# A change to a kernel

A Trainium2 kernel in raw Bass. Each change is traced through the code before it is run; then its result is given, and at the end why.

## The inputs

From the reference program:

~~~python
kernel_name = 'mk_decoder_preln_d1_seqx_r4_0ad0e3'
~~~

The reference program's inputs, by name, type and shape:

~~~text
x: float32 [8, 512, 256]
ctx_512: float32 [8, 512, 128]
L0_attn_W_qkv: float32 [768, 256]
L0_attn_b_qkv: float32 [768]
L0_attn_W_out: float32 [256, 256]
L0_attn_b_out: float32 [256]
L0_xattn_Wk: float32 [256, 256]
L0_xattn_bk: float32 [256]
L0_xattn_Wq: float32 [256, 256]
L0_xattn_bq: float32 [256]
L0_xattn_Wv: float32 [256, 256]
L0_xattn_bv: float32 [256]
L0_xattn_Wck: float32 [128, 256]
L0_xattn_bck: float32 [256]
L0_xattn_Wcq: float32 [256, 256]
L0_xattn_bcq: float32 [256]
L0_xattn_Wcv: float32 [128, 256]
L0_xattn_bcv: float32 [256]
L0_xattn_Wp: float32 [256, 256]
L0_xattn_bp: float32 [256]
L0_ffn_Wg: float32 [256, 16]
L0_ffn_w1: float32 [16, 256, 1024]
L0_ffn_w2: float32 [16, 1024, 256]
~~~

## The kernel

This version passes the check below. Parts that the changes do not touch are left out, as marked.

~~~python
from contextlib import ExitStack
import numpy as np
import concourse.bass as bass
from concourse import mybir
F32 = mybir.dt.float32
F16 = mybir.dt.float16
BF16 = mybir.dt.bfloat16
U32 = mybir.dt.uint32
ALU = mybir.AluOpType
ACT = mybir.ActivationFunctionType
AX_X = mybir.AxisListType.X
P = 128
NB, T, D, DC = 8, 512, 256, 128
H, HD = 16, 16
TT = T // P
FT = D // P
GH = 4
# ... lines 18 to 22 left out
E, CAP, F = 16, NB * T // 16, 1024
FF = F // P
PART = 64
STACK = 3 * HD
MROWS = STACK + 2
PAIRS = H // 2
S_BANKS = ((1, 2), (0, 1), (2, 0)) * 10 + ((1, 2), (1, 0))
WSCALE = 16.0
MSCALE = 1024.0
# ... lines 32 to 42 left out
class Body:
    def __init__(self, kind, prev, nxt, nx2, n, dn=0, route=False):
        self.kind, self.prev, self.nxt, self.nx2, self.route = kind, prev, nxt, nx2, route
# ... lines 46 to 49 left out
        self.ln_steps = (2, 4, 5, 6) if kind else (2, 3, 4, 5)
        self.route_steps = (11, 14, 16, 17) if kind else (12, 13, 14, 15)
        self.chain_slots = (22, 23, 24, 25, 26) if kind else (22, 23, 23, 25, 25)
        self.recip_slot, self.norm_slot = (7, 9) if kind else (5, 6)
        self.load_slots = ((2, 3, 6, 7, 8, 9, 10, 11) if nxt == "A" else (1, 2, 3, 6, 7, 8, 9, 10)) if kind else (2, 2, 3, 3, 4, 4, 5, 5)
# ... lines 55 to 61 stand in the diff
            else self.base[sem] + k
    def batch(self, ahead=0):
        n = self.n + ahead
        if n < NB:
            return n + self.dn * self.i if self.dn else n
        b = (n - NB) // 2
        return b + (self.dn // 2) * self.i if self.dn else b
    def counts(self):
# ... lines 70 to 86 left out
        ln = int(self.nx2 in ("A", "B"))
        rt = int(self.route)
        c["bn_done"] = c["ln_var"] = c["ln_rstd"] = c["ln_out"] = ln + rt
        c["ln_step"] = 3 * (ln + rt)
        c["x_bias"] = ln
        c["xT_out"] = c["xT_lo"] = 2 * ln
        c["ctx_in"] = 16 * int(self.nx2 == "C")
        c["ctxT_out"] = c["ctxT_lo"] = int(self.nx2 == "C")
# ... lines 95 to 101 stand in the diff
        c["v_out"] = 4 if prep else 0
        c["x_out"] = 2 if self.fin else 0
        c["zT_out"] = 2 * rt
        c["route_dve"] = ROUTE_STEPS * rt
# ... lines 106 to 110 left out
    def av(self, t):
        kind = self.kind if t >= 3 else self.prev
# ... lines 113 to 116 left out
        first = q_from(kind, unit % 8 // 2)
# ... lines 118 to 120 left out
        return sum(self.av(i) is not None for i in range(t + 1))
    def jobs(self):
        out = []
        if self.nxt:
            out += [(0 if self.kind else 2, "v", 0), (2 if self.kind else 4, "v", 1), (29, "negmax", 0)]
        if self.kind:
# ... lines 127 to 133 stand in the diff
            out += [(7, "ctxT", 0), (9, "proj", 0), (11, "proj", 1), (14, "proj", 2), (17, "proj", 3)]
        if self.fin:
            out += [(25 if self.nx2 == "A" else 24, "out", 0), (28, "out", 1)] if self.kind else [(8, "out", 0), (9, "out", 1)]
        if self.route:
            out += [(19, "zT", 0), (20, "zT", 1), (22, "logits", 0), (25, "count", 0)]
# ... lines 139 to 146 stand in the diff
            return "negmax_rows", (j if j else 4) if self.kind else 1
        return {"xT": ("xT_lo", j + 1), "ctxT": ("ctxT_lo", 1), "zT": ("zT_out", j + 1), "v": ("v_out", 2 * j + 2),
                "out": ("x_out", j + 1), "logits": ("route_dve", 2),
                "count": ("route_dve", 12)}[name]
# ... lines 151 to 153 left out
def plan():
    blocks = [
# ... lines 156 to 161 left out
        (1, [Body("B", "A", "C", "B", 8)]),
        (1, [Body("C", "B", "B", "C", 9)]),
        (1, [b for n in range(10, 22, 2) for b in (Body("B", "C", "C", "B", n), Body("C", "B", "B", "C", n + 1, route=True))]),
        (1, [Body("B", "C", "C", None, 22)]),
        (1, [Body("C", "B", None, None, 23, route=True)]),
# ... lines 167 to 172 stand in the diff
            for s, k in b.counts().items():
                b.base[s] = total.get(s, 0) + cycle.get(s, 0)
# ... lines 175 to 191 left out
def need(eng, sem, value):
    if not isinstance(value, int) or value > 0:
        eng.wait_ge(sem, value)
def build(nc, a):
    blocks, total = plan()
    ctx = ExitStack()
    with ctx:
        def sb(name, shape, dt):
            return ctx.enter_context(nc.sbuf_tensor(name, shape, dt))
        def sem(name):
            return ctx.enter_context(nc.semaphore(name))
# ... lines 203 to 206 left out
        psS = ctx.enter_context(nc.psum_tensor("psS", [P, RING_S, T], F32))
        psK = ctx.enter_context(nc.psum_tensor("psK", [P, RING_K, T], F32))
        psO = ctx.enter_context(nc.psum_tensor("psO", [P, T], F32))
        psM = ctx.enter_context(nc.psum_tensor("psM", [P, T], F32))
        X = sb("X", [P, NB, TT * D], F32)
        stack = sb("stack", [P, 2, 2, PAIRS * T], F16)
        spare = sb("spare", [P, 8192], F32)
        probs = sb("probs", [P, P_RING, 2, T], F32)
        V = sb("V", [P, 2, TT, H * 2 * HD], F32)
        parts = sb("parts", [P, 2, FT, 2, T], F16)
        xn = sb("xn", [P, TT, D], F32)
        xT = sb("xT", [P, 2, FT, T], F16)
        U = sb("U", [P, 2, T], F32)
# ... lines 220 to 229 left out
        shared = sb("shared", [P, 3072 + 1536], F32)
        rope_cs = shared[:, 0:1024].rearrange("p (s t) -> p s t", s=2)
# ... lines 232 to 237 stand in the diff
        ctxT = shared[:, 1536:2048].bitcast(F16).rearrange("p (a t) -> p a t", a=2)
        zT = shared[:, 2048:3072].rearrange("p (f t) -> p f t", f=FT)
# ... lines 240 to 265 left out
        raw_qkv = raw[:, 0:1536].rearrange("p (k n) -> p k n", k=FT)
# ... lines 267 to 274 left out
        zeros = spare[:, 0:2048]
        mconst = spare[0:2, 2048:2048 + PAIRS * T // 2].bitcast(F16)
# ... lines 277 to 287 left out
        psH = [psS[:, 0, :], psS[:, 1, :], psS[:, 2, :], psK[:, 0, :]]
        psY = [psK[:, 1, :], psK[:, 2, :]]
        psR = [psO[:, :], psM[:, :]]
# ... lines 291 to 298 stand in the diff
                                            for n in ("ew1_in", "ew2_in", "rows_in"))
        rowsT_done, rows_hi, rows_lo, hid_done, hid_hi, hid_lo, y_done, y_out, w1_hi, w1_lo, w2_hi, w2_lo = (
            sem(n) for n in ("rowsT_done", "rows_hi", "rows_lo", "hid_done", "hid_hi", "hid_lo", "y_done", "y_out",
                             "w1_hi", "w1_lo", "w2_hi", "w2_lo"))
        back_in, put_done = ([sem(f"{n}_{c}") for c in range(2)] for n in ("back_in", "put_done"))
# ... lines 304 to 312 left out
        def product(out, left, right, ks):
            steps = [(k, x, y) for k in ks for x, y in products]
            for k, x, y in steps:
                mm = nc.tensor.matmul(out, left(x, k), right(y, k), start=(k, x, y) == steps[0], stop=(k, x, y) == steps[-1])
            return mm
        def stack_of(parity, q_or_k):
            return stack[:, parity, q_or_k, :].rearrange("p (h t) -> p h t", h=PAIRS)
# ... lines 320 to 328 stand in the diff
            return t // 8 - 1 if b.kind and t > 2 and t % 8 == 2 else None
        def expert_hi(act, e, c, loaded, which):
# ... lines 331 to 338 left out
        block = ctx.enter_context(nc.Block())
        @block.sync
# ... lines 341 to 357 stand in the diff
                    sp.dma_start(raw_x[:, j, :, :], a[name].rearrange("(k p) n -> p k n", p=P)).then_inc(w_in, 16)
                sp.dma_start(raw_c[:, 0, :], a["L0_xattn_Wck"]).then_inc(w_in, 16)
                sp.dma_start(raw_c[:, 1, :], a["L0_xattn_Wcv"]).then_inc(w_in, 16)
                sp.dma_start(raw_p, a["L0_xattn_Wp"].rearrange("(k p) n -> p k n", p=P)).then_inc(w_in, 16)
                sp.dma_start(wg[:, :, :], a["L0_ffn_Wg"].rearrange("(k p) n -> p k n", p=P)).then_inc(w_in, 16)
            rows_flat, back_flat = (d.rearrange("(p r) d -> p (r d)", p=P) for d in (rows_dram, back_dram))
            def clear(k):
                dst = rows_flat if k < 16 else back_flat
                n = 512 if k < 32 else 64
                sp.dma_start(dst[:, 512 * (k % 16 if k < 32 else 16):][:, 0:n], zeros[:, 0:n]).then_inc(rows_zero, 16)
            for b in stretches(sp, blocks):
# ... lines 369 to 380 stand in the diff
                            for hh in range(2):
                                sp.dma_start(stack[PART * hh + STACK:PART * hh + MROWS, par, 1, :], mconst).then_inc(stack_set, 16)
                    if b.route and t == 14:
                        need(sp, s["x_out"], b.at("x_out", 2 if b.fin else 0))
                        gb = b.batch(-1) if b.kind is None else b.batch(-2)
                        sp.dma_start(a["out"][bass.ds(gb, 1)].rearrange("o (t p) d -> p (o t) d", p=P),
                                     X[:, bass.ds(gb, 1), :].rearrange("p o (t d) -> p (o t) d", t=TT)).then_inc(s["x_stored"], 16)
                    if t == 0 and b.nx2 == "C":
                        need(sp, s["ctxT_out"], b.at("ctxT_out"))
                        if b.n == 7:
                            sp.wait_ge(s["lo_out"], b.at("lo_out"))
                        sp.dma_start(ctx_sb, a["ctx"][bass.ds(b.batch(2), 1)].rearrange("o (t p) c -> p (o t) c", p=P)
                                     ).then_inc(s["ctx_in"], 16)
                    for slot, name, g in jobs:
                        if name == "negmax" and t == slot:
                            sp.wait_ge(s["negmax_rows"], b.at("negmax_rows", g if b.kind and g else (4 if b.kind else 1)))
                            for part in range(2):
                                sp.dma_start(stack_of(b.parity if g else np_, 0)[STACK + part::PART, 2 * g:2 * g + 2, :],
# ... lines 399 to 408 stand in the diff
                        mine = t > 2
                        k = (1 if b.prev else 0) + g + 1 if mine else 1
# ... lines 411 to 413 left out
                        for ft in range(FT):
                            sp.dma_start(packed[2 * HD * g:2 * HD * (g + 1), ft, :],
                                         U[PART * ft + HD:PART * ft + 3 * HD, g % 2, :]).then_inc(s[f"packed_{g % 2}"], 16)
                            sp.dma_start(sums[PART * ft + HD * g:PART * ft + HD * (g + 1), :],
                                         U[PART * ft:PART * (ft + 1):3 * HD, g % 2, :]).then_inc(s[f"packed_{g % 2}"], 16)
# ... lines 419 to 436 left out
                    for slot, name, j in jobs:
# ... lines 438 to 444 stand in the diff
                                             parts[:, qk, ft, half, :]).then_inc(s["parts_stored"], 16)
# ... lines 446 to 478 left out
        def _(pe):
# ... lines 480 to 482 left out
            def keep_last(b, name, j):
# ... lines 484 to 489 left out
                if (name, j) == ("zT", 0):
# ... lines 491 to 493 left out
            def spare_bank(b, t):
# ... lines 495 to 506 stand in the diff
                for t in range(SLOTS):
                    av = b.av(t)
                    if av:
                        prev, unit, q0, q1, first = av
# ... lines 511 to 518 left out
                        for i in range(GH):
                            mm = nc.tensor.matmul(psO[32 * i:32 * i + 32, q0:q1], v_of(par)[:, kt, 2 * g + i % 2 + PAIRS * (i // 2), :],
# ... lines 521 to 554 left out
                    def exponents():
# ... lines 556 to 565 left out
                        for hh in range(2):
                            rows = slice(PART * hh, PART * hh + MROWS)
                            mm = nc.tensor.matmul(psK[:, banks[hh], q0:T], stack_of(b.parity, 1)[rows, hp, kt * P:(kt + 1) * P],
# ... lines 569 to 572 left out
                        if b.kind == "B":
# ... lines 574 to 577 left out
                            for hh in range(2):
                                rows = slice(PART * hh, PART * (hh + 1))
                                mm = nc.tensor.matmul(psK[:, banks[hh], q0:q0 + P], unit_b[rows, :], mask_k[rows, :], start=False,
                                                      stop=True, skip_group_check=True)
                                mm.then_inc(s["scores_k"], 1)
# ... lines 583 to 586 left out
                    for idx, (slot, name, j) in enumerate(jobs):
                        if slot != t:
                            continue
# ... lines 590 to 596 stand in the diff
                            route = name == "zT"
                            ln_no = int(b.nx2 in ("A", "B")) + 1 if route else 1
                            pe.wait_ge(s["ln_out"], b.at("ln_out", ln_no))
                            for tt in range(TT):
                                mm = nc.tensor.transpose(bank[:, tt * P:(tt + 1) * P], xn[:, tt, j * P:(j + 1) * P], ident)
                        elif name == "ctxT":
                            pe.wait_ge(s["ctx_in"], b.at("ctx_in", 16))
                            for tt in range(TT):
                                mm = nc.tensor.transpose(psM[:, tt * P:(tt + 1) * P], ctx_sb[:, tt, :], ident)
                        elif name == "proj":
                            ft, qk = j // 2, j % 2
                            if j == 0 and b.nx2 != "C":
                                pe.wait_ge(s["xT_lo"], b.at("xT_lo", 2))
                                if b.n < 0:
                                    pe.wait_ge(w_lo, 1)
                            if b.nx2 == "C" and qk == 1:
                                pe.wait_ge(s["ctxT_lo"], b.at("ctxT_lo", 1))
                                mm = product(psM[:, :], lambda x, k: wc[:, 0, x, ft * P:(ft + 1) * P],
                                             lambda y, k: ctxT[:, y, :], range(1))
                            else:
                                def w(x, k):
# ... lines 618 to 624 stand in the diff
                                out = psM[:, i * D:(i + 1) * D]
                                if b.nxt == "C":
                                    mm = product(out, lambda x, k: ctxT[:, x, tt * P:(tt + 1) * P], lambda y, k: wc[:, 1, y, :],
                                                 range(1))
                                    continue
                                mm = product(out, lambda x, k: xT[:, x, k, tt * P:(tt + 1) * P],
                                             lambda y, k: wqkv[:, y, k, 2 * D:3 * D] if b.nxt == "A" else wx[:, 2, y, k, :],
                                             range(FT))
                        elif name == "negmax":
# ... lines 634 to 636 left out
                            mm = nc.tensor.transpose(psM[0:TT * GH, 0:P], negmax[:, g % 2, :], ident)
                        elif name == "out":
                            pe.wait_ge(s["attn_out"], b.at("attn_out", FT if b.n == 24 else 1))
                            w = wo1 if b.fin == "A" else wp
                            for i in range(2):
                                tt = 2 * j + i
                                mm = product(bank[:, i * D:(i + 1) * D], lambda x, k: attn[:, x, k, tt * P:(tt + 1) * P],
                                             lambda y, k: w[:, y, k, :], range(FT))
                        elif name == "logits":
                            pe.wait_ge(s["zT_out"], b.at("zT_out", 2))
                            pe.wait_ge(w_in, 16 * 9)
                            for tt in range(TT):
                                for k in range(FT):
                                    mm = nc.tensor.matmul(psM[:, tt * E:(tt + 1) * E], zT[:, k, tt * P:(tt + 1) * P],
# ... lines 651 to 676 left out
            def hidden(e, c):
                pe.wait_ge(w1_lo, e + 1)
                pe.wait_ge(rows_lo, e + 1)
                for f2 in range(FF // 2):
                    need(pe, hid_lo, e * 4 + f2 - 3)
                    for i in range(2):
                        f = 2 * f2 + i
                        mm = product(psH[f2][:, i * CAP:(i + 1) * CAP], lambda x, k: w1_parts[c][:, x, k, f * P:(f + 1) * P],
                                     lambda y, k: rowsT[c][:, y, k, :], range(FT))
                    mm.then_inc(hid_done, 1)
            def output(e, c, free):
# ... lines 688 to 690 left out
                for st in range(2):
                    mm = product(psY[c][:, st * D:(st + 1) * D], lambda x, f: hT[c][:, x, f, st * P:(st + 1) * P],
# ... lines 693 to 711 left out
            output(E - 2, 0, E - 3)
            output(E - 1, 1, E - 2)
# ... lines 714 to 725 stand in the diff
                if b.n == 0:
# ... lines 727 to 733 stand in the diff
                    if b.n == 24 and t == b.attn_slot:
                        for ft in range(FT):
                            act.wait_ge(s["attn_sum"], b.at("attn_sum", ft + 1))
                            nc.scalar.copy(attn[:, 0, ft, :], recipB[:, ft, :]).then_inc(s["attn_hi"], 1)
                    elif b.fin and t == b.attn_slot:
                        act.wait_ge(*((s["attn_mul"], b.at("attn_mul", 1)) if b.fin == "A" else
                                      (s["attn_sum"], b.at("attn_sum", 1))))
                        need(act, s["x_out"], b.at("x_out"))
                        nc.scalar.copy(attn[:, 0, :, :], recipB[:, :, :]).then_inc(s["attn_hi"], 1)
# ... lines 743 to 769 left out
                    for idx, (slot, name, j) in enumerate(jobs):
                        if slot == t and name in ("xT", "zT", "ctxT", "proj", "negmax"):
                            act.wait_ge(s["jobs_done"], b.at("jobs_done", idx + 1))
                            if name == "xT":
                                need(act, s["v_out"], b.at("v_out"))
                                nc.scalar.copy(xT[:, 0, j, :], psM[:, :]).then_inc(s["xT_out"], 1)
                            elif name == "zT":
                                nc.scalar.copy(zT[:, j, :], job_bank(b, name, j)).then_inc(s["zT_out"], 1)
                            elif name == "ctxT":
                                nc.scalar.copy(ctxT[:, 0, :], psM[:, :]).then_inc(s["ctxT_out"], 1)
                            elif name == "proj":
# ... lines 781 to 788 stand in the diff
                                        need(act, s["parts_stored"], b.at("parts_stored"))
                                    nc.scalar.activation(parts[:, qk, ft, 0, :], psM[:, :], ACT.Identity, bias=bias
                                                         ).then_inc(s["hi_out"], 1)
                            else:
# ... lines 793 to 795 left out
                                nc.scalar.mul(mrows[:, 0, :], psM[0:TT * GH, 0:P], 1.0 / MSCALE).then_inc(s["negmax_hi"], 1)
                        if name == "proj" and b.nx2 == "A" and t == slot + (5 if b.n < 0 else 7):
# ... lines 798 to 804 stand in the diff
            def rows_high(e, c):
                act.wait_ge(rowsT_done, e + 1)
                need(act, hid_done, e * 4 - 4)
                nc.scalar.copy(rowsT[c][:, 0, :, :], psR[c].rearrange("p (m s) -> p m s", m=FT)).then_inc(rows_hi, 1)
# ... lines 809 to 814 left out
            def step(e, c, loaded, ahead=True):
# ... lines 816 to 834 left out
        def _(dve):
# ... lines 836 to 847 left out
            def layernorm(b, batch, t, steps, k):
                if t in steps[0:2]:
                    for tt in (0, 1) if t == steps[0] else (2, 3):
                        o = nc.vector.bn_stats(stats[:, tt, :], X[:, bass.ds(batch, 1), tt * D:(tt + 1) * D].rearrange("p o d -> p (o d)"))
                if t == steps[1]:
                    o.then_inc(s["bn_done"], 1)
                    need(dve, s["bn_done"], b.at("bn_done", k))
                    mean_e, ss_e, mean_o, ss_o = (stats[:, :, c] for c in (1, 2, 4, 5))
                    nc.vector.tensor_tensor(lnt[:, 0, :], mean_e, mean_o, ALU.add)
                    nc.vector.tensor_tensor(lnt[:, 1, :], mean_e, mean_o, ALU.subtract)
                    nc.vector.tensor_tensor(lnt[:, 2, :], ss_e, ss_o, ALU.add).then_inc(s["ln_step"], 1)
                    dve.wait_ge(s["ln_step"], b.at("ln_step", 3 * k - 2))
                    nc.vector.tensor_tensor(lnt[:, 3, :], lnt[:, 1, :], lnt[:, 1, :], ALU.mult).then_inc(s["ln_step"], 1)
                    nc.vector.tensor_scalar(lnt[:, 5, :], lnt[:, 0, :], 0.5, None, ALU.mult)
                    dve.wait_ge(s["ln_step"], b.at("ln_step", 3 * k - 1))
                    nc.vector.scalar_tensor_tensor(out=lnt[:, 4, :], in0=lnt[:, 3, :], scalar=D / 4.0, in1=lnt[:, 2, :],
                                                   op0=ALU.mult, op1=ALU.add).then_inc(s["ln_step"], 1)
                    dve.wait_ge(s["ln_step"], b.at("ln_step", 3 * k))
                    nc.vector.tensor_scalar(lnt[:, 6, :], lnt[:, 4, :], 1.0 / D, LN_EPS, ALU.mult, ALU.add
                                            ).then_inc(s["ln_var"], 1)
                if t in steps[2:4]:
                    dve.wait_ge(s["ln_rstd"], b.at("ln_rstd", k))
                    need(dve, s["scattered"], b.at("scattered"))
                    need(dve, s["xT_out"], b.at("xT_out", 2 * (k - 1)))
                    for tt in (0, 1) if t == steps[2] else (2, 3):
                        o = nc.vector.tensor_scalar(xn[:, tt, :], X[:, bass.ds(batch, 1), tt * D:(tt + 1) * D].rearrange("p o d -> p (o d)"),
                                                    lnt[:, 5, tt:tt + 1], rstd[:, tt:tt + 1], ALU.subtract, ALU.mult)
                if t == steps[3]:
                    o.then_inc(s["ln_out"], 1)
            for b in stretches(dve, blocks):
# ... lines 878 to 880 left out
                for t in range(SLOTS):
# ... lines 882 to 903 left out
                    if b.n == 24 and t == 5:
# ... lines 905 to 911 left out
                        for ft in range(FT):
                            nc.vector.tensor_tensor(recipB[:, ft, :], attn_b[:, ft, :], recipB[:, ft, :], ALU.add
                                                    ).then_inc(s["attn_sum"], 1)
                        for ft in range(FT):
                            dve.wait_ge(s["attn_hi"], b.at("attn_hi", ft + 1))
                            nc.vector.tensor_tensor(attn[:, 1, ft, :], recipB[:, ft, :], attn[:, 0, ft, :], ALU.subtract
# ... lines 918 to 932 stand in the diff
                        lo, hi = slice(0, PART), slice(PART, P)
# ... lines 934 to 943 left out
                        nc.vector.memset(mask_q[hi, hi], NEG).then_inc(cst_set, 1)
# ... lines 945 to 961 stand in the diff
                            continue
                        done = b.at("jobs_done", idx + 1)
                        if name == "proj" and b.nx2 != "A":
                            ft, qk = j // 2, j % 2
                            dve.wait_ge(s["hi_out"], b.at("hi_out", j + 1))
                            nc.vector.scalar_tensor_tensor(
                                out=parts[:, qk, ft, 1, :], in0=psM[:, :],
                                scalar=bias_qk[:, 2 * "ABC".index(b.nx2) + qk, ft:ft + 1], in1=parts[:, qk, ft, 0, :],
                                op0=ALU.add, op1=ALU.subtract).then_inc(s["lo_out"], 1)
# ... lines 971 to 1071 left out
            def step(e, c, loaded, put):
# ... lines 1073 to 1081 left out
            with dve.Fori(0, E // 2 - 2) as i:
                step(i * 2 + 3, 1, i * 16 + 32, i * 32 + 32)
                step(i * 2 + 4, 0, i * 16 + 32, i * 32 + 32)
            relu_low(E - 1, 1)
            for c in range(2):
                result(E - 2 + c, c, 16 * (E // 2), 16 * (E - 2))
# ... lines 1088 to 1097 stand in the diff
            for b in stretches(pool, blocks):
# ... lines 1099 to 1106 stand in the diff
                        need(pool, s["ln_out"], b.at("ln_out", 1))
                        xs = X[:, bass.ds(b.batch(2), 1), :].rearrange("p o (t d) -> p (o t) d", t=TT)
                        bo = bias_o[:, 0 if b.nx2 == "A" else 1, None, :].to_broadcast([P, TT, D])
                        nc.gpsimd.tensor_tensor(xs, xs, bo, ALU.add).then_inc(s["x_bias"], 1)
                    if t == b.norm_slot and b.prev and b.kind:
# ... lines 1112 to 1114 left out
                        nc.gpsimd.tensor_tensor(attn_b if b.prev == "B" else recipB[:, :, :], packed[:, :, :],
                                                recipB[:, :, :], ALU.mult).then_inc(s["attn_mul"], 1)
                        if b.prev == "C":
                            pool.wait_ge(s["attn_mul"], b.at("attn_mul", 1))
                            nc.gpsimd.tensor_tensor(recipB[:, :, :], attn_b, recipB[:, :, :], ALU.add
                                                    ).then_inc(s["attn_sum"], 1)
                    if b.fin and b.kind and t == b.attn_slot + 1:
                        pool.wait_ge(s["attn_hi"], b.at("attn_hi", 1))
# ... lines 1123 to 1145 stand in the diff
                    if b.route and t == 15:
                        need(pool, s["back_scattered"], b.at("back_scattered"))
                        need(pool, s["x_out"], b.at("x_out", 2 if b.fin else 0))
                        gb = b.batch(-1) if b.kind is None else b.batch(-2)
                        nc.gpsimd.tensor_copy(back[:, :, 0:D], X[:, bass.ds(gb, 1), :].rearrange("p o (t d) -> p (o t) d", t=TT)
                                              ).then_inc(s["back_set"], 1)
                    if b.route and t == b.scatter_slots[0]:
                        pool.wait_ge(s["index_out"], b.at("index_out", 1))
                        nc.gpsimd.tensor_tensor(back[:, :, D], rs[:, 3, :], gate_scale[:, :], ALU.mult).then_inc(s["gate_set"], 1)
# ... lines 1155 to 1191 left out
    before = (i[:, None] < i[None, :]).astype(np.float32)
# ... lines 1193 to 1199 left out
    rope = np.stack([np.cos(freqs)[:, col].T, np.sin(freqs)[:, col].T * np.where(i % 2, 1, -1)[:, None]]).astype(np.float32)
# ... lines 1201 to 1207 left out
    consts, rope = _constants()
# ... lines 1209 to 1224 left out
~~~

## The check

Each version is built for the chip and then run in the instruction-level simulator with its race detector on. The run must end, and the outputs must be finite and agree with the reference within bounds. A version can fail by a data race, a semaphore race, a deadlock, NaN or inf, wrong values, a read of memory that it has not written, or a refusal by the build. The simulator fills memory that was never written with NaN and refuses most reads of bytes that still belong to an earlier tile. The race detector takes semaphore waits and drains, with what follows from them, as order. Queue order serves between TensorE's matmuls and transposes, except in the row-tile case below; on another engine it does not order a compute instruction's write after an earlier compute instruction's read, whatever the distance. It also counts as data races, when nothing orders them, two engines on one PSUM bank and 32-partition quadrant, reads included; two matmuls from different row tiles of one tiling mode into one bank and quadrant; and two Pool instructions in which different Q7 cores both read or both write the same 16 partitions, the cores being counted from each operand's start partition. A wait on an engine's compute instruction covers its earlier compute instructions. Most reads of SBUF or PSUM bytes last written under another tensor's name are refused, padding included.

## Change 1, to the kernel above

~~~diff
--- before.py
+++ after.py
@@ -55,7 +55,7 @@
         self.warm_job = WARM_JOB.get(kind, {})
         self.warm_end = WARM_END.get(kind if route else (kind or "") + (nx2 or ""), {})
         self.warm_rows = {16: 3} if kind == "B" else {0: 3}
-        self.n, self.dn = n, dn
+        self.n, self.dn, self.ahead = n, dn, None
         self.base, self.stride, self.i = {}, {}, 0
     def at(self, sem, k=0):
         return self.base[sem] + self.i * self.stride.get(sem, 0) + k if self.stride.get(sem, 0) \
@@ -95,7 +95,9 @@
         rope = 4 * int(self.nx2 == "A")
         for s in ("rope_in", "rope_cos", "rope_sin", "rope_out"):
             c[s] = rope
-        c["swap_in_0"] = c["swap_in_1"] = 16 * rope
+        c["swap_in_0"] = c["swap_in_1"] = 16 * rope if self.n >= 0 else 0
+        for j in range(4):
+            c[f"first_swap_{j}"] = 32 if self.n < 0 else 0
         c["hi_out"] = c["lo_out"] = 4 if self.nx2 else 0
         c["parts_stored"] = 128 if self.nx2 else 0
         c["stack_in"] = 16 * len(LOADS) if prep else 0
@@ -127,7 +129,7 @@
             out += [(5, "negmax", 1), (13, "negmax", 2), (21, "negmax", 3)]
         if self.nx2 == "A":
             out += [(6 if self.n < 0 else 7, "xT", 0), (7 if self.n < 0 else 9, "xT", 1)]
-            out += [({-2: 9, -1: 17}[self.n] + 2 * j if self.n < 0 else 11 + 4 * j, "proj", j) for j in range(4)]
+            out += [(9 + 2 * j if self.n < 0 else 11 + 4 * j, "proj", j) for j in range(4)]
         if self.nx2 == "B":
             out += [(8, "xT", 0), (10, "xT", 1), (14, "proj", 0), (16, "proj", 1), (18, "proj", 2), (22, "proj", 3)]
         if self.nx2 == "C":
@@ -139,8 +141,10 @@
         return sorted(out, key=lambda j: j[0])
     def freed(self, idx):
         if idx < 0:
-            return ("rope_in" if self.n < 0 else "negmax_rows" if self.kind else "route_dve"), 0
+            return ("jobs_done" if self.n == -2 else "rope_in" if self.n < 0 else "negmax_rows" if self.kind else "route_dve"), 0
         _, name, j = self.jobs()[idx]
+        if name == "proj" and self.n < 0:
+            return "rope_in", 1
         if name == "proj":
             return ("rope_in" if self.nx2 == "A" else "lo_out"), j + 1
         if name == "negmax":
@@ -167,6 +171,8 @@
         (1, [Body(None, "C", None, None, 24, route=True)]),
     ]
     total = {}
+    for (_, (first,)), (_, (second,)) in (blocks[0:2],):
+        first.ahead = second
     for times, bodies in blocks:
         cycle = {}
         for b in bodies:
@@ -232,6 +238,8 @@
         rope_x = shared[:, 1024:2048].rearrange("p (s t) -> p s t", s=2)
         rope_s = shared[:, 2048:3072].rearrange("p (s t) -> p s t", s=2)
         rope_c = xn[:, :, :].rearrange("p (s k) d -> p s (k d)", s=2)
+        first_x = spare[:, 4096:6144].rearrange("p (s t) -> p s t", s=4)
+        first_s = spare[:, 6144:8192].rearrange("p (s t) -> p s t", s=4)
         wqkv = shared[:, 3072:4608].bitcast(F16).rearrange("p (a k n) -> p a k n", a=2, k=FT)
         attn_b = shared[:, 0:1024].rearrange("p (f t) -> p f t", f=FT)
         ctx_sb = shared[:, 1024:1536].rearrange("p (t c) -> p t c", t=TT)
@@ -291,8 +299,9 @@
         back_sb = [probs[:, c, :, :].rearrange("p h t -> p (h t)")[:, 0:2 * (D + 2)].rearrange("p (s d) -> p s d", s=2)
                    for c in range(2)]
         s = {name: sem(name) for name in total}
-        x0_in, x1_in, x_in, w_in, wqkv_in, bias_in, cst_in, w_hi, w_lo = (
-            sem(n) for n in ("x0_in", "x1_in", "x_in", "w_in", "wqkv_in", "bias_in", "cst_in", "w_hi", "w_lo"))
+        later_x = [sem(f"x{n}_in") for n in range(2, NB)]
+        x0_in, x1_in, w_in, raw_in, wqkv_in, bias_in, cst_in, w_hi, w_lo = (
+            sem(n) for n in ("x0_in", "x1_in", "w_in", "raw_in", "wqkv_in", "bias_in", "cst_in", "w_hi", "w_lo"))
         rows_zero, spare_set, stack_set, cst_set, v_ones, misc_set = (
             sem(n) for n in ("rows_zero", "spare_set", "stack_set", "cst_set", "v_ones", "misc_set"))
         ew1_in, ew2_in, rows_in = ([sem(f"{n}_{c}") for c in range(2)]
@@ -320,9 +329,17 @@
         def v_of(parity):
             return V[:, parity, :, :].rearrange("p k (h c) -> p k h c", h=H)
         def job_bank(b, name, j):
+            if b.n < 0 and name == "proj" and j:
+                return psK[:, j - 1, :]
             if b.n == 24 and name in ("out", "zT"):
                 return {("out", 0): psM[:, :], ("out", 1): psK[:, 0, :], ("zT", 0): psK[:, 1, :], ("zT", 1): psK[:, 2, :]}[name, j]
             return psM[:, :]
+        def rope_bufs(b, j):
+            if b.n < 0:
+                return first_x[:, j, :], first_s[:, j, :], U[:, j % 2, :]
+            return rope_x[:, j % 2, :], rope_s[:, j % 2, :], rope_c[:, j % 2, :]
+        def swapped(b, j):
+            return (f"first_swap_{j}", 32) if b.n < 0 else (f"swap_in_{j % 2}", 32 * (j // 2 + 1))
         def evacuated(b, t):
             if t == 2 and b.prev:
                 return NG - 1
@@ -341,17 +358,16 @@
         def _(sp):
             sp.dma_start(X[:, 0, :].rearrange("p (t d) -> p t d", t=TT),
                          a["x"][0].rearrange("(t p) d -> p t d", p=P)).then_inc(x0_in, 16)
-            sp.dma_start(raw_qkv, a["W_qkv_T"].rearrange("(k p) n -> p k n", p=P)).then_inc(wqkv_in, 16)
+            sp.dma_start(raw_qkv, a["W_qkv_T"].rearrange("(k p) n -> p k n", p=P)).then_inc(raw_in, 16)
+            sp.dma_start(X[:, 1, :].rearrange("p (t d) -> p t d", t=TT),
+                         a["x"][1].rearrange("(t p) d -> p t d", p=P)).then_inc(x1_in, 16)
             for j, src in enumerate((a["L0_attn_b_out"], a["L0_xattn_bp"])):
                 sp.dma_start(bias_o[:, j, :], src.rearrange("(o n) -> o n", o=1).to_broadcast([P, D])).then_inc(bias_in, 16)
             for j, src in enumerate((a["L0_attn_b_qkv"][2 * D:3 * D], a["L0_xattn_bv"], a["L0_xattn_bcv"])):
                 sp.dma_start(bias_v[:, j, :], src.rearrange("(o n) -> o n", o=1).to_broadcast([P, D])).then_inc(bias_in, 16)
-            sp.dma_start(X[:, 1, :].rearrange("p (t d) -> p t d", t=TT),
-                         a["x"][1].rearrange("(t p) d -> p t d", p=P)).then_inc(x1_in, 16)
-            def load_rest():
-                for n in range(2, NB):
-                    sp.dma_start(X[:, n, :].rearrange("p (t d) -> p t d", t=TT),
-                                 a["x"][n].rearrange("(t p) d -> p t d", p=P)).then_inc(x_in, 16)
+            def load_x(n):
+                sp.dma_start(X[:, n, :].rearrange("p (t d) -> p t d", t=TT),
+                             a["x"][n].rearrange("(t p) d -> p t d", p=P)).then_inc(later_x[n - 2], 16)
             def load_weights():
                 sp.dma_start(raw_o, a["W_out_T"].rearrange("(k p) n -> p k n", p=P)).then_inc(w_in, 16)
                 for j, name in enumerate(("L0_xattn_Wq", "L0_xattn_Wk", "L0_xattn_Wv", "L0_xattn_Wcq")):
@@ -369,12 +385,13 @@
                 np_ = 1 - b.parity
                 jobs = b.jobs()
                 for t in range(SLOTS):
-                    if b.n == -1 and t == 0:
+                    if b.n == -2 and t == 0:
                         load_weights()
                     if b.n == 0 and t == 0:
                         sp.wait_ge(w_lo, 5)
-                    if b.n == -1 and t == 3:
-                        load_rest()
+                    for n, at, slot in ((2, -1, 17), (3, -1, 18), (4, 0, 12), (5, 0, 23), (6, 1, 12), (7, 1, 23)):
+                        if (b.n, t) == (at, slot):
+                            load_x(n)
                     if b.n == -1 and t == 4:
                         sp.wait_ge(spare_set, 2)
                         for par in range(2):
@@ -399,10 +416,11 @@
                                              mrows[:, part, :]).then_inc(s[f"negmax_in_{g % 2}"], 16)
                     for slot, name, j in jobs:
                         if name == "proj" and b.nx2 == "A" and t == slot:
-                            need(sp, s["lo_out"], b.at("lo_out", j - 1))
+                            need(sp, s["lo_out"], b.at("lo_out", j - (3 if b.n < 0 else 1)))
                             sp.wait_ge(s["rope_in"], b.at("rope_in", j + 1))
+                            rx, rs_, _ = rope_bufs(b, j)
                             for o in range(2):
-                                sp.dma_start(rope_s[o::2, j % 2, :], rope_x[1 - o::2, j % 2, :]).then_inc(s[f"swap_in_{j % 2}"], 16)
+                                sp.dma_start(rs_[o::2, :], rx[1 - o::2, :]).then_inc(s[swapped(b, j)[0]], 16)
                     ago = {2: 0, 16: 6, 24: 6, 30: 4}.get(t)
                     g = evacuated(b, t - ago) if ago is not None else None
                     if g is not None:
@@ -438,7 +456,7 @@
                         if name != "proj":
                             continue
                         ft, qk = j // 2, j % 2
-                        if t == (slot + 6 if b.n < 0 else (22, 25, 30, 31)[j] if b.nx2 == "A" else slot + 2):
+                        if t == (slot + 7 if b.n < 0 else (22, 25, 30, 31)[j] if b.nx2 == "A" else slot + 2):
                             sp.wait_ge(s["lo_out"], b.at("lo_out", j + 1))
                             for half in range(2):
                                 sp.dma_start(parts_dram[b.parity, qk, ft, 1 - half if qk else half].rearrange("d (h t) -> h d t", h=PAIRS),
@@ -495,12 +513,13 @@
                 need(pe, s["exp_done"], b.at("exp_done", 2 * t))
                 return psK[:, 3 - sum(S_BANKS[t]), :]
             pe.wait_ge(cst_in, 16)
-            pe.wait_ge(wqkv_in, 16 * 8)
             for b in stretches(pe, blocks):
                 np_ = 1 - b.parity
                 if b.n == -1:
                     pe.wait_ge(cst_set, 15)
+                    pe.wait_ge(s["rope_in"], b.at("rope_in"))
                 if b.n == 0:
+                    pe.wait_ge(s["rope_in"], b.at("rope_in"))
                     pe.wait_ge(v_ones, 2)
                     pe.wait_ge(w_lo, 5)
                 jobs = b.jobs()
@@ -590,7 +609,7 @@
                         if b.n == 24:
                             keep_last(b, name, j)
                         freed = b.freed(idx - 1)
-                        if b.n != 24 or (name, j) not in (("out", 1), ("zT", 1)):
+                        if not (b.n < 0 and name == "proj" and j) and (b.n != 24 or (name, j) not in (("out", 1), ("zT", 1))):
                             need(pe, s[freed[0]], b.at(*freed))
                         bank = job_bank(b, name, j)
                         if name == "xT" or name == "zT":
@@ -618,7 +637,7 @@
                                     if b.nx2 == "A":
                                         return wqkv[:, x, k, qk * D + ft * P:qk * D + (ft + 1) * P]
                                     return wx[:, 3 if b.nx2 == "C" else qk, x, k, ft * P:(ft + 1) * P]
-                                mm = product(psM[:, :], w, lambda y, k: xT[:, y, k, :], range(FT))
+                                mm = product(bank, w, lambda y, k: xT[:, y, k, :], range(FT))
                         elif name == "v":
                             for i in range(2):
                                 tt = 2 * j + i
@@ -714,12 +733,13 @@
         @block.scalar
         def _(act):
             act.dma_start(consts[:, :], a["consts"]).then_inc(cst_in, 16)
-            act.dma_start(rope_cs, a["rope"].rearrange("s p t -> p s t")).then_inc(wqkv_in, 16)
             for j, name in enumerate(("A_bq", "A_bk", "L0_xattn_bq", "L0_xattn_bk", "L0_xattn_bcq", "L0_xattn_bck")):
                 src = a["L0_attn_b_qkv"][D * j:D * (j + 1)] if j < 2 else a[name]
                 with nc.allow_non_contiguous_dma("a bias per feature, once"):
                     act.dma_start(bias_qk[:, j, :], src.rearrange("(f p) -> p f", p=P)).then_inc(wqkv_in, 16)
-            act.wait_ge(wqkv_in, 16 * 8)
+                if j == 1:
+                    act.dma_start(rope_cs, a["rope"].rearrange("s p t -> p s t")).then_inc(wqkv_in, 16)
+            act.wait_ge(raw_in, 16)
             nc.scalar.mul(to_split[0][0][0], to_split[0][0][1], WSCALE).then_inc(w_hi, 1)
             for b in stretches(act, blocks):
                 np_ = 1 - b.parity
@@ -727,7 +747,9 @@
                     act.wait_ge(w_lo, 5)
                 jobs = b.jobs()
                 for t in range(SLOTS):
-                    if b.n == -1 and t == 9:
+                    if b.n == -2 and t == 9:
+                        act.wait_ge(wqkv_in, 16 * 7)
+                    if b.n == -1 and t == 17:
                         act.wait_ge(w_in, 16 * 9)
                         for dst, src in to_split[1][0:4]:
                             nc.scalar.mul(dst, src, WSCALE).then_inc(w_hi, 1)
@@ -781,8 +803,8 @@
                                 ft, qk = j // 2, j % 2
                                 bias = bias_qk[:, 2 * "ABC".index(b.nx2) + qk, ft:ft + 1]
                                 if b.nx2 == "A":
-                                    need(act, s["rope_out"], b.at("rope_out", j - 1))
-                                    nc.scalar.activation(rope_x[:, j % 2, :], psM[:, :], ACT.Identity, bias=bias,
+                                    need(act, s["rope_out"], b.at("rope_out", j - (3 if b.n < 0 else 1)))
+                                    nc.scalar.activation(rope_bufs(b, j)[0], job_bank(b, name, j), ACT.Identity, bias=bias,
                                                          scale=1.0 / WSCALE).then_inc(s["rope_in"], 1)
                                 else:
                                     if j == 0:
@@ -798,7 +820,7 @@
                             act.wait_ge(s["rope_out"], b.at("rope_out", j + 1))
                             if j == 0:
                                 need(act, s["parts_stored"], b.at("parts_stored"))
-                            nc.scalar.copy(parts[:, j % 2, j // 2, 0, :], rope_s[:, j % 2, :]).then_inc(s["hi_out"], 1)
+                            nc.scalar.copy(parts[:, j % 2, j // 2, 0, :], rope_bufs(b, j)[1]).then_inc(s["hi_out"], 1)
                         if name == "logits" and slot == t:
                             act.wait_ge(s["route_dve"], b.at("route_dve", 2))
                             nc.scalar.activation(rt[:, 1, :], rt[:, 0, :], ACT.Exp).then_inc(s["route_exp"], 1)
@@ -918,15 +940,19 @@
                                                     ).then_inc(s["attn_out"], 1)
                         for which in range(2):
                             expert_lo(1, 1, which)
-                    if ln and t in b.ln_steps:
+                    if ln and t in b.ln_steps and b.n != -1:
                         if b.nx2 == "A" and t == b.ln_steps[0]:
                             if b.n < 0:
-                                dve.wait_ge(*((x0_in, 16) if b.n == -2 else (x1_in, 16)))
-                            elif b.n == 0:
-                                dve.wait_ge(x_in, 16 * (NB - 2))
+                                dve.wait_ge(x0_in, 16)
+                            else:
+                                dve.wait_ge(later_x[b.n], 16)
                         layernorm(b, b.batch(2), t, b.ln_steps, 1)
                     if b.n == -2 and t == 7:
                         split_low(*to_split[0], 1)
+                    if b.n == -2 and t == 8:
+                        dve.wait_ge(x1_in, 16)
+                        for step in b.ahead.ln_steps:
+                            layernorm(b.ahead, b.ahead.batch(2), step, b.ahead.ln_steps, 1)
                         dve.wait_ge(cst_in, 16)
                         nc.vector.tensor_copy(ident_h[:, :], ident).then_inc(cst_set, 1)
                         nc.vector.tensor_copy(tri, consts[:, 3 * P:4 * P]).then_inc(cst_set, 1)
@@ -945,17 +971,31 @@
                         nc.vector.tensor_copy(mask_k[hi, hi], consts[hi, 2 * P + PART:3 * P]).then_inc(cst_set, 1)
                         nc.vector.memset(mask_k[:, lo], NEG).then_inc(cst_set, 1)
                         nc.vector.memset(ones_bf[:, :], 1.0).then_inc(cst_set, 1)
-                    if b.n == -1 and t == 9:
+                    if b.n == -1 and t == 17:
                         nc.vector.tensor_scalar(bias_qk[:, 2:6, :], bias_qk[:, 2:6, :], WSCALE, None, ALU.mult)
                         for o in range(4):
                             split_low(to_split[1][o], to_split[1][4 + o], o + 2)
                     if b.n == -1 and t == 0:
-                        dve.wait_ge(wqkv_in, 16 * 8)
+                        dve.wait_ge(wqkv_in, 16 * 7)
                         dve.wait_ge(bias_in, 16 * 5)
-                    if b.n == -2 and t == 25:
+                    if b.n == -2 and t == 9:
                         for c in (0, 3 * HD):
                             nc.vector.memset(V[:, :, :, :].rearrange("p a k (h c) -> p (a k h) c", h=PAIRS)[:, :, c:c + HD], 1.0
                                              ).then_inc(v_ones, 1)
+                    for slot, name, j in jobs:
+                        if name == "proj" and b.n == -2 and t == slot + 2:
+                            rx, rs_, rc = rope_bufs(b, j)
+                            if j == 0:
+                                dve.wait_ge(wqkv_in, 16 * 7)
+                            dve.wait_ge(s[swapped(b, j)[0]], b.at(*swapped(b, j)))
+                            nc.vector.tensor_tensor(rs_, rs_, rope_cs[:, 1, :], ALU.mult).then_inc(s["rope_sin"], 1)
+                            dve.wait_ge(s["rope_cos"], b.at("rope_cos", j + 1))
+                            dve.wait_ge(s["rope_sin"], b.at("rope_sin", j + 1))
+                            nc.vector.tensor_tensor(rs_, rs_, rc, ALU.add).then_inc(s["rope_out"], 1)
+                        if name == "proj" and b.n == -2 and t == slot + 5:
+                            dve.wait_ge(s["hi_out"], b.at("hi_out", j + 1))
+                            nc.vector.tensor_tensor(parts[:, j % 2, j // 2, 1, :], rope_bufs(b, j)[1], parts[:, j % 2, j // 2, 0, :],
+                                                    ALU.subtract).then_inc(s["lo_out"], 1)
                     for idx, (slot, name, j) in enumerate(jobs):
                         behind = int(b.kind is not None and name in ("proj", "xT", "ctxT", "v"))
                         if slot + behind != t:
@@ -1088,10 +1128,10 @@
         @block.gpsimd
         def _(pool):
             pool.wait_ge(misc_set, 2)
-            pool.wait_ge(wqkv_in, 16 * 8)
-            nc.gpsimd.memset(zeros, 0.0).then_inc(spare_set, 1)
-            pair = float(np.array([MSCALE, MSCALE], np.float16).view(np.float32)[0])
-            nc.gpsimd.memset(mconst.bitcast(F32), pair).then_inc(spare_set, 1)
+            def constants():
+                nc.gpsimd.memset(zeros, 0.0).then_inc(spare_set, 1)
+                pair = float(np.array([MSCALE, MSCALE], np.float16).view(np.float32)[0])
+                nc.gpsimd.memset(mconst.bitcast(F32), pair).then_inc(spare_set, 1)
             def rstd_of(b, k):
                 need(pool, s["ln_var"], b.at("ln_var", k))
                 nc.gpsimd.tensor_tensor(rstd[:, :], lnt[:, 6, :], minus_half[:, :], ALU.pow).then_inc(s["ln_rstd"], 1)
@@ -1099,8 +1139,13 @@
                 jobs = b.jobs()
                 ln = int(b.nx2 in ("A", "B"))
                 for t in range(SLOTS):
-                    if ln and t == b.ln_steps[1]:
+                    if ln and t == b.ln_steps[1] and b.n != -1:
                         rstd_of(b, 1)
+                    if b.n == -2 and t == b.ln_steps[1]:
+                        constants()
+                    if b.n == -2 and t == 8:
+                        rstd_of(b.ahead, 1)
+                        pool.wait_ge(wqkv_in, 16 * 7)
                     if ln and t == b.ln_steps[3] + 1:
                         if b.n == -2:
                             pool.wait_ge(bias_in, 16 * 5)
@@ -1123,23 +1168,31 @@
                         nc.gpsimd.tensor_tensor(attn[:, 1, :, :], recipB[:, :, :], attn[:, 0, :, :], ALU.subtract
                                                 ).then_inc(s["attn_out"], 1)
                     for slot, name, j in jobs:
-                        if name == "proj" and b.nx2 == "A":
+                        if name == "proj" and b.n == -2 and t == slot + 1:
+                            pool.wait_ge(s["rope_in"], b.at("rope_in", j + 1))
+                            need(pool, s["rope_out"], b.at("rope_out", j - 1))
+                            nc.gpsimd.tensor_tensor(rope_bufs(b, j)[2], rope_bufs(b, j)[0], rope_cs[:, 0, :], ALU.mult
+                                                    ).then_inc(s["rope_cos"], 1)
+                        if name == "proj" and b.nx2 == "A" and b.n > -2:
+                            rx, rs_, rc = rope_bufs(b, j)
+                            if j == 0 and t == slot + 1 and b.n == -1:
+                                pool.wait_ge(s["lo_out"], b.at("lo_out"))
                             if t == slot + 1:
                                 pool.wait_ge(s["rope_in"], b.at("rope_in", j + 1))
                                 if j > 1 or b.n < 0:
                                     need(pool, s["rope_out"], b.at("rope_out", j - 1))
-                                nc.gpsimd.tensor_tensor(rope_c[:, j % 2, :], rope_x[:, j % 2, :], rope_cs[:, 0, :], ALU.mult
+                                nc.gpsimd.tensor_tensor(rc, rx, rope_cs[:, 0, :], ALU.mult
                                                         ).then_inc(s["rope_cos"], 1)
                                 pool.wait_ge(s["rope_cos"], b.at("rope_cos", j + 1))
-                                pool.wait_ge(s[f"swap_in_{j % 2}"], b.at(f"swap_in_{j % 2}", 32 * (j // 2 + 1)))
-                                nc.gpsimd.tensor_tensor(rope_s[:, j % 2, :], rope_s[:, j % 2, :], rope_cs[:, 1, :], ALU.mult
+                                pool.wait_ge(s[swapped(b, j)[0]], b.at(*swapped(b, j)))
+                                nc.gpsimd.tensor_tensor(rs_, rs_, rope_cs[:, 1, :], ALU.mult
                                                         ).then_inc(s["rope_sin"], 1)
                                 pool.wait_ge(s["rope_sin"], b.at("rope_sin", j + 1))
-                                nc.gpsimd.tensor_tensor(rope_s[:, j % 2, :], rope_s[:, j % 2, :], rope_c[:, j % 2, :], ALU.add
+                                nc.gpsimd.tensor_tensor(rs_, rs_, rc, ALU.add
                                                         ).then_inc(s["rope_out"], 1)
                             if t == slot + (5 if b.n < 0 else 7):
                                 pool.wait_ge(s["hi_out"], b.at("hi_out", j + 1))
-                                nc.gpsimd.tensor_tensor(parts[:, j % 2, j // 2, 1, :], rope_s[:, j % 2, :], parts[:, j % 2, j // 2, 0, :],
+                                nc.gpsimd.tensor_tensor(parts[:, j % 2, j // 2, 1, :], rs_, parts[:, j % 2, j // 2, 0, :],
                                                         ALU.subtract).then_inc(s["lo_out"], 1)
                     if b.route and t == b.route_steps[1]:
                         rstd_of(b, ln + 1)
~~~

### Trace

1. Hunks in order.
- Body fields: `self.ahead`, later set to the n=-1 Body on the n=-2 Body.
- `counts`: `swap_in_*` is 0 for n<0, and four `first_swap_j` of 32 appear.
- `jobs`: n=-1 proj slots go from 17+2j to 9+2j.
- `freed`: new rows for n=-2 and for proj at n<0.
- Buffers: `first_x` = spare 4096:6144, `first_s` = spare 6144:8192.
- Semaphores: `later_x` (six) replaces `x_in`; `raw_in` is new.
- Helpers: `job_bank` (psK banks 0..2 for proj j=1..3), `rope_bufs` (U as the cos product), `swapped`.
- SP: load order, `load_weights` at n=-2 t=0, `load_x` slots, swap, store at slot+7.
- PE: initial wqkv wait dropped, `rope_in` waits added, `need` skipped for early proj j>0, `product(bank, ...)`.
- ACT: rope table queued third, waits of 16 and 112, weight split at t=17.
- DVE: n=-1 layernorm run at n=-2 t=8, V ones at t=9, rope and low parts of n=-2.
- Pool: constants deferred, early rstd, rope split by body.

2. Input counts. `wqkv_in` now gets six bias loads and one rope table: 7*16 = 112, which equals every printed `wqkv_in` wait. `raw_in` gets one 16, and ACT waits 16 before reading `raw_qkv`. ACT issues its DMAs before it waits, so no self-wait arises. PE's dropped wait covered no direct operand: the weights come through `pe.wait_ge(w_lo, 1)` and the identity through `cst_in`.

3. Is bias_qk or rope_cs read early? ACT waits 112 at n=-2 t=9, before the first proj activation. DVE waits 112 at rope j=0 (t=11). Pool waits 112 at t=8, its first cos product being at t=10. All readers are covered.

4. X loads. Tile 2 is issued at n=-1 t=17 and waited by `later_x[0]` at n=0; tile 7 is issued at n=1 t=23 and waited by `later_x[5]` at n=5. Each has its own semaphore at 16. Lines 156 to 161 of the block list are left out; the index fits if bodies 0 to 5 carry nx2 "A" unrolled, as every printed block has times 1. Pool's bias addition follows `ln_out`, so it inherits the load.

5. Layernorm ahead. DVE at t=8 waits `x1_in`, then bn_stats, `bn_done` at 2. That wait covers DVE's earlier reads of lnt and rstd. Pool at t=8 waits `ln_var` 2 and gives `ln_rstd` 2. Does xn get overwritten while PE transposes n=-2? `need(dve, s["xT_out"], b.at("xT_out", 2 * (k - 1)))` is base 2 for n=-1, so both n=-2 transposes have been evacuated. stats is rewritten before `bn_done`, but n=-2's `ln_step` waits already cover its readers.

6. Is there a cycle at t=8? Pool's earlier waits are `ln_var` 1, `bias_in`, `ln_out` 1. DVE passes t=6 and t=7 with the xT low copies and split_low, which need only ACT and PE work from before. ACT's second xT copy follows PE's second transpose, which needs `xT_lo` 1 from t=6. No cycle there. n=-1 skips both its own layernorm and its own rstd, so counts stay at one each. The loop variable `step` is rebound by the later `def step`, before its calls.

7. PSUM. In n=-2, proj j=0 takes psM after `xT_lo` 2; j=1..3 take psK 0, 1, 2 without a need, where no printed earlier use exists. For n=-1 the same banks return: `pe.wait_ge(s["rope_in"], b.at("rope_in"))` is 4, so ACT's four reads are over. At n=0 it is 8, before scores reach psK. The next psM user after the early proj is negmax at 29, with `rope_in` 1 of that body: psM was read by proj 0 alone. ACT reading psK j-1 beside PE on psK j touches different banks. Warm matmuls are in omitted lines and cannot be judged.

8. first_x and first_s reuse. ACT at n=-1, j=0 needs `rope_out` 4+0-3 = 1; j=3 needs 4. `rope_out` j+1 follows DVE's waits on `rope_cos` and on the swap, so both readers of first_x[j] are done. SP's swap needs `lo_out` 4+j-3 = j+1, after the ACT high copy and the DVE low subtraction that read first_s[j]. The slices are disjoint from zeros 0:2048 and mconst 2048:4096. Other aliases of spare sit in left-out lines.

9. Swap semaphores. DVE waits 32 on `first_swap_j`; n=-1 waits 64. Can n=-1's increments meet the first wait? They issue only after `lo_out` j+1, which DVE gives after that wait. Both DMAs of a pair must land for 32, so the partial-completion hazard the Trainium skill describes for shared DMA semaphores does not bite. `swap_in_*` now starts at base 0 for n=0, matching no early increments.

10. Mixed incrementers: `rope_sin`, `rope_out` and `lo_out` come from DVE at n=-2 and Pool at n=-1. Pool waits `lo_out` 4 before its first n=-1 rope instruction, which orders all DVE increments before.

11. U as cos buffer. In n=-2, Pool writes U[j%2] at t=10, 12, 14, 16; j=2 needs `rope_out` 1, so DVE has read j=0. n=-1 j=0 starts after `lo_out` 4. At n=0 evacuation first reaches U at t=10; DVE at t=5 waits `ln_rstd`, which Pool raises after its whole n=-1 work. Closed for a DVE writer; an ACT writer reaches the same order through its t=7 xT copy, which follows PE's `ln_out` wait.

12. parts and stores. ACT's n=-1 high copy j=0 needs `parts_stored` 128. SP stores at slot+7 wait `lo_out` j+1, for n=-2 from DVE at slot+5. ACT's high copy at slot+5 waits `rope_out` from DVE at slot+2: forward progress holds.

13. Weights moved. Nine loads give 144, waited by ACT at n=-1 t=17. `load_weights` at n=-2 t=0 now runs beside raw_qkv's split; raw_qkv owns raw 0:1536, and the offsets of the rest are left out. PE and ACT still wait `w_lo` 5 at n=0. DVE scales bias rows 2:6, while ACT reads only rows 0 and 1 before n=0. V ones at t=9 precede the n=-1 v jobs, and columns 0:16 and 48:64 stay separate from values.

14. Operands: Pool touches U, first_x and rope_cs, all SBUF; each PSUM output is one bank; ten more semaphores is small growth.

15. Weighing: no printed line yields a fault. The riskiest new access is psK reuse by unguarded proj matmuls, closed by PE's `rope_in` waits at n=-1 and n=0. Residual risk lies in warm matmul banks and the spare and raw aliases in left-out lines; a bank race would be the likeliest failure. The forecast is a pass.

Verdict before the run: it passes the check (chance of passing: 75 in 100).

### Result

The version passed the check. It also gave the right result on a Trainium2 chip.

## Why change 1 passed

A near version failed with a semaphore race:

~~~text
SemaphoreRace: SP (I-76) increments semaphore 135:swap_in_0 from 32 to 48 and is not ordered after DVE (I-20567)'s wait for it >= 32, which can be met by SP (I-70) (incremented it to 16), SP (I-71) (incremented it to 32) and also by SP (I-71) (incremented it to 32) and this update: on hardware the wait may pass after either.
~~~

From that version to this one (the hunks that bear on the fault; 3 others are left out):

~~~diff
--- before.py
+++ after.py
@@ -96,5 +96,7 @@
         for s in ("rope_in", "rope_cos", "rope_sin", "rope_out"):
             c[s] = rope
-        c["swap_in_0"] = c["swap_in_1"] = 16 * rope
+        c["swap_in_0"] = c["swap_in_1"] = 16 * rope if self.n >= 0 else 0
+        for j in range(4):
+            c[f"first_swap_{j}"] = 32 if self.n < 0 else 0
         c["hi_out"] = c["lo_out"] = 4 if self.nx2 else 0
         c["parts_stored"] = 128 if self.nx2 else 0
@@ -336,4 +339,6 @@
                 return first_x[:, j, :], first_s[:, j, :], U[:, j % 2, :]
             return rope_x[:, j % 2, :], rope_s[:, j % 2, :], rope_c[:, j % 2, :]
+        def swapped(b, j):
+            return (f"first_swap_{j}", 32) if b.n < 0 else (f"swap_in_{j % 2}", 32 * (j // 2 + 1))
         def evacuated(b, t):
             if t == 2 and b.prev:
@@ -416,5 +421,5 @@
                             rx, rs_, _ = rope_bufs(b, j)
                             for o in range(2):
-                                sp.dma_start(rs_[o::2, :], rx[1 - o::2, :]).then_inc(s[f"swap_in_{j % 2}"], 16)
+                                sp.dma_start(rs_[o::2, :], rx[1 - o::2, :]).then_inc(s[swapped(b, j)[0]], 16)
                     ago = {2: 0, 16: 6, 24: 6, 30: 4}.get(t)
                     g = evacuated(b, t - ago) if ago is not None else None
@@ -983,5 +988,5 @@
                             if j == 0:
                                 dve.wait_ge(wqkv_in, 16 * 7)
-                            dve.wait_ge(s[f"swap_in_{j % 2}"], b.at(f"swap_in_{j % 2}", 32 * (j // 2 + 1)))
+                            dve.wait_ge(s[swapped(b, j)[0]], b.at(*swapped(b, j)))
                             nc.vector.tensor_tensor(rs_, rs_, rope_cs[:, 1, :], ALU.mult).then_inc(s["rope_sin"], 1)
                             dve.wait_ge(s["rope_cos"], b.at("rope_cos", j + 1))
@@ -1180,5 +1185,5 @@
                                                         ).then_inc(s["rope_cos"], 1)
                                 pool.wait_ge(s["rope_cos"], b.at("rope_cos", j + 1))
-                                pool.wait_ge(s[f"swap_in_{j % 2}"], b.at(f"swap_in_{j % 2}", 32 * (j // 2 + 1)))
+                                pool.wait_ge(s[swapped(b, j)[0]], b.at(*swapped(b, j)))
                                 nc.gpsimd.tensor_tensor(rs_, rs_, rope_cs[:, 1, :], ALU.mult
                                                         ).then_inc(s["rope_sin"], 1)
~~~

It could most easily have broken at the first body's pair swaps. Body n=-2 issues `proj` j=0..3 two slots apart, and SP's swap waits `need(sp, s["lo_out"], b.at("lo_out", j - (3 if b.n < 0 else 1)))`. For j=2 that value is -1, so no wait is emitted; `rope_in` 3 does not depend on DVE's swap wait.

In the near version j=0 and j=2 both incremented `swap_in_0`, 32 each. DVE's j=0 wait for 32 could then be met partly by the j=2 swap. The message says this: I-70 and I-71 take it to 32, while I-76, raising it from 32 to 48, is not ordered after DVE's wait. I-76 is likely the first j=2 DMA.

Here `swapped` gives each j its own `first_swap_j`, used by SP, DVE and Pool, so within n=-2 exactly two DMAs feed each wait for 32. The next increments come in n=-1, where `lo_out` 4+j-3 = j+1 is waited. DVE raises that count after its swap wait.

The rule is in the message. The Trainium skill's DMA page gives the hardware reason: two DMAs in flight sharing one semaphore can fill each other's count.

The trace in hindsight. The forecast was right. Step 9 decided it: 32 per semaphore, and n=-1's increments held behind `lo_out` j+1. It did not state the case of the near run, j=0 and j=2 of one body sharing a count; step 15 instead called psK reuse the riskiest.

Two details of the trace are off, without bearing on the verdict: on ACT's queue the rope table of step 1 is fourth, after `consts` and two bias loads (it is third among the `wqkv_in` loads), and step 6's list of Pool's earlier waits leaves out `pool.wait_ge(misc_set, 2)`. Recounted: 7*16 = 112, nine loads 144, n=-1 `rope_out` needs 1 to 4, ten more semaphores net.

Steps 4, 7, 8 and 13 left doubts on omitted lines: the block list, warm matmul banks, and the spare and raw aliases. The passing run settles those for the checker, and the correct chip result was reported separately.

To carry over. When DMA issue is moved ahead of its consumer, check for each semaphore wait whether a later DMA on the same semaphore can be issued both before that wait has passed and before the increments that the wait counts have all arrived. Where it can, look for a semaphore per transfer in flight, and check the order again where the next body reuses it.
